# A change to a kernel

A Trainium2 kernel in raw Bass. Each change is traced through the code before it is run; then its result is given, and at the end why.

## The inputs

The reference program's inputs, by name, type and shape:

~~~text
x: float32 [1, 256, 1024]
ctx_4096: float32 [1, 4096, 1024]
L0_xattn_Wq: float32 [1024, 4096]
L0_xattn_Wk: float32 [1024, 512]
L0_xattn_Wv: float32 [1024, 512]
L0_xattn_Wo: float32 [4096, 1024]
L0_attn_qkv_w: float32 [12288, 1024]
L0_attn_out_w: float32 [1024, 4096]
L0_attn_gate_w: float32 [4096, 1024]
L0_attn_norm_w: float32 [4096]
L0_ffn_A: float32 [4, 16, 1024]
L0_ffn_B: float32 [4, 1024, 16]
L0_ffn_Wr: float32 [4, 1024]
~~~

## The kernel

This version passes the check below. Parts that the changes do not touch are left out, as marked.

~~~python
from contextlib import ExitStack
import numpy as np
import concourse.bass as bass
from concourse import mybir
F32 = mybir.dt.float32
F32R = mybir.dt.float32r
ALU = mybir.AluOpType
ACT = mybir.ActivationFunctionType
AX = mybir.AxisListType
P = 128
HIDDEN = 1024
KT = HIDDEN // P
TOK = 256
QT = TOK // P
# ... lines 15 to 17 left out
HEADS = 32
D = 128
# ... lines 20 to 23 left out
BANK = 512
CCHUNK = 512
NCHUNK = CTX // CCHUNK
EXPERTS = 4
LORA = 16
ER = EXPERTS * LORA
class Alloc:
    def __init__(self, nc, ctx, prefix):
        self.nc, self.ctx, self.prefix = nc, ctx, prefix
    def sb(self, name, shape, dt=F32):
        return self.ctx.enter_context(self.nc.sbuf_tensor(self.prefix + name, shape, dt))
    def ps(self, name, shape, dt=F32):
        return self.ctx.enter_context(self.nc.psum_tensor(self.prefix + name, shape, dt))
    def sem(self, name):
        return self.ctx.enter_context(self.nc.semaphore(self.prefix + name))
def f32(ap):
    return ap.bitcast(F32)
def carve(region, col, *shape):
    names = "abcd"[:len(shape)]
    return region[:, col:col + int(np.prod(shape))].rearrange(
        f"p ({' '.join(names)}) -> p {' '.join(names)}", **dict(zip(names, shape)))
class Shared:
    def __init__(self, a):
        self.r = [a.sb(f"split{i}", [P, KV], F32R) for i in range(2)]
        self.f = a.sb("full", [P, KV])
        self.stage = a.sb("stage", [P, 2 * PIECE])
def three_pass(pe, out, w_hi, w_lo, m_hi, m_lo, first, last):
    pe.matmul(out, w_hi, m_hi, start=first, stop=False)
    pe.matmul(out, w_hi, m_lo, start=False, stop=False)
    return pe.matmul(out, w_lo, m_hi, start=False, stop=last)
class LayerNorm:
    def __init__(self, a, x_sb, h, turned, hT_hi, hT_lo, ident):
        self.x_sb, self.h, self.turned = x_sb, h, turned
        self.hT_hi, self.hT_lo, self.ident = hT_hi, hT_lo, ident
# ... lines 58 to 69 left out
        self.lo_ready = a.sem("ln_lo_ready")
    def dve_rows(self, dve, t):
        step = 9 * t
        one = slice(t, t + 1)
        for half in range(2):
            dve.bn_stats(self.stats[:, t, half, :], self.x_sb[:, t, half * 512:(half + 1) * 512]).then_inc(self.small, 1)
# ... lines 76 to 82 left out
        dve.tensor_tensor(self.t0[:, one], self.r0[:, one], self.r0[:, one], ALU.mult).then_inc(self.small, 1)
        dve.wait_ge(self.small, step + 6)
        dve.tensor_tensor(self.t0[:, one], self.t0[:, one], self.ve[:, one], ALU.mult).then_inc(self.small, 1)
        dve.wait_ge(self.small, step + 7)
        dve.tensor_scalar(self.t0[:, one], self.t0[:, one], -0.5, 1.5, ALU.mult, ALU.add).then_inc(self.small, 1)
        dve.wait_ge(self.small, step + 8)
        dve.tensor_tensor(self.rstd[:, one], self.r0[:, one], self.t0[:, one], ALU.mult).then_inc(self.small, 1)
        dve.wait_ge(self.small, step + 9)
        dve.tensor_scalar(self.h[:, t, :], self.x_sb[:, t, :], self.mv[:, t, 0:1], self.rstd[:, one],
                          ALU.subtract, ALU.mult).then_inc(self.h_ready, 1)
# ... lines 93 to 101 left out
    def act_hi(self, act):
        for b in range(KT // 2):
            act.wait_ge(self.turned_ready, b + 1)
            act.activation(self.hT_hi[:, 2 * b:2 * b + 2, :], self.turned[:, 2 * b:2 * b + 2, :],
                           ACT.Copy).then_inc(self.hi_ready, 1)
    def dve_lo(self, dve):
        for b in range(KT // 2):
            dve.wait_ge(self.hi_ready, b + 1)
            dve.tensor_tensor(self.hT_lo[:, 2 * b:2 * b + 2, :], self.turned[:, 2 * b:2 * b + 2, :],
                              f32(self.hT_hi[:, 2 * b:2 * b + 2, :]), ALU.subtract).then_inc(self.lo_ready, 1)
def project_keys_values(nc, x, ctxT, wk, wv, x_sb, hT_hi, hT_lo, ident, kT_dram, v_dram, shared):
    with ExitStack() as ctx:
# ... lines 114 to 125 left out
        v_ps = a.ps("v_ps", [P, CCHUNK // P, BANK])
# ... lines 127 to 138 left out
        v_ready = a.sem("v_ready")
# ... lines 140 to 145 left out
        def load(sp, c):
            sp.dma_start(c_raw[:, :, :], ctxT[bass.ds(c, 1)].rearrange("c p k n -> p (c k) n")).then_inc(c_in, 16)
# ... lines 148 to 209 left out
        def copy_values(dve, c, tiles):
            dve.wait_ge(v_stored, 16 * (c + 1))
            for t in range(tiles):
                dve.wait_ge(v_ready, VT * c + t + 1)
                dve.tensor_copy(v_out[:, :, t, :], v_ps[:, t, :].rearrange("p (g d) -> p g d", d=D)).then_inc(v_copied, 1)
# ... lines 215 to 251 left out
        def values(pe, c, hi, lo, tiles, t0=0):
            for t in range(t0, tiles):
# ... lines 254 to 258 left out
                last.then_inc(v_ready, 1)
        @block.tensor
        def _(pe):
# ... lines 262 to 285 left out
            pe.wait_ge(ln.lo_ready, KT // 2)
# ... lines 287 to 289 left out
PIECES = 4
PIECE = KV // PIECES
# ... lines 292 to 304 left out
def cross_attention(nc, wq, kT_dram, v_dram, hT_hi, hT_lo, ident, ones, oT_dram, shared, proj):
    with ExitStack() as ctx:
# ... lines 307 to 313 left out
        w_hi = a.sb("w_hi", [P, KT, D], F32R)
        w_lo = a.sb("w_lo", [P, KT, D], F32R)
# ... lines 316 to 320 left out
        neg_max = a.sb("neg_max", [P, 2, QT])
        sums = a.sb("sums", [P, 2, QT, PIECES])
        total = a.sb("total", [P, QT])
        inverse = a.sb("inverse", [P, QT])
        diag = a.sb("diag", [P, TOK])
        scale_rows = a.sb("scale_rows", [P, TOK])
        o_out = [a.sb(f"o_out{i}", [P, TOK]) for i in range(2)]
        s_ps = a.ps("s_ps", [P, NS, BANK])
        t_ps = a.ps("t_ps", [P, 2, 2, TOK])
        o_ps = a.ps("o_ps", [P, 2, TOK])
        m_ps = a.ps("m_ps", [P, 2, TOK])
        piece_asked = a.sem("piece_asked")
        piece_in = [a.sem(f"piece_in{i}") for i in range(2)]
        piece_hi = a.sem("piece_hi")
        piece_lo = a.sem("piece_lo")
        w_in = a.sem("w_in")
# ... lines 337 to 345 left out
        turned = a.sem("turned")
        pT_hi_ready = a.sem("pT_hi_ready")
        pT_lo_ready = a.sem("pT_lo_ready")
        pv_done = a.sem("pv_done")
        sum_ready = a.sem("sum_ready")
        diag_ready = a.sem("diag_ready")
# ... lines 352 to 358 stand in the diff
                for u in range(2):
                    kv_head_slot(eng, g, GROUP * g + u, u, last)
                with eng.Fori(1, GROUP // 2 - 1) as i:
# ... lines 362 to 365 left out
            with eng.Fori(0, KVH - 1) as g:
# ... lines 367 to 370 left out
        def ahead(n, par, j):
            return (n, par, j + LAG) if j + LAG < PAIRS else (n + 1, 1 - par, j + LAG - PAIRS)
# ... lines 373 to 375 left out
        def load_weight(sp, n):
            sp.wait_ge(w_lo_ready, n + 1)
            sp.dma_start(w_raw[:, :, :], wq[bass.ds(n, 1)].rearrange("h p k d -> p (h k) d")).then_inc(w_in, 16)
        def load_piece(sp, g, i):
            sp.wait_ge(piece_lo, 2 * PIECES * g + i + 1)
            sp.sem_inc(piece_asked, 1)
            source = (kT_dram[bass.ds(g, 1)].rearrange("g p n -> (g p) n") if i < PIECES else
                      v_dram[bass.ds(g, 1)].rearrange("g p t d -> (g p) (t d)"))
            c0 = i % PIECES * PIECE
            sp.dma_start(stage[i % 2][:, :], source[:, c0:c0 + PIECE]).then_inc(piece_in[i % 2], 16)
        def store_o(sp, n, par):
            sp.wait_ge(o_ready, n + 2)
            sp.dma_start(oT_dram[bass.ds(n, 1)].rearrange("h p n -> (h p) n"), o_out[par][:, :]).then_inc(o_stored[par], 16)
        def sync_slot(sp, g, n, u, last):
            if flags(u, last)[1]:
                load_weight(sp, n + 2)
            if not last and u == GROUP - 2:
                for i in range(PIECES):
# ... lines 394 to 397 left out
            if last and u == GROUP - 1:
                sp.wait_ge(s_ready, NU * HEADS)
                sp.wait_ge(turned, PAIRS * (HEADS - 1))
                sp.wait_ge(piece_lo, 2 + 2 * PIECES * KVH)
                for par in range(2):
                    sp.wait_ge(o_stored[par], 16 * (HEADS // 2))
# ... lines 404 to 407 left out
        def _(sp):
            for par in range(2):
                sp.sem_inc(o_stored[par], 16)
# ... lines 411 to 414 left out
            load_piece(sp, 0, 4)
            load_piece(sp, 0, 5)
# ... lines 417 to 424 stand in the diff
            if not first and i < PIECES:
                act.wait_ge(s_ready, NU * (GROUP * g - 1) + UPR + -(-end // BANK))
            if not first and i >= PIECES:
                act.wait_ge(pv_done, NPT + PAIRS * (GROUP * g - 1) + -(-end // (2 * P)))
            to = (kT_hi if i < PIECES else v_hi)[:, end - PIECE:end]
            act.activation(to, stage[i % 2][:, :], ACT.Copy).then_inc(piece_hi, 1)
        def act_weight(act, n):
            act.wait_ge(w_in, 16 * (n + 1))
            act.wait_ge(q_ready, n + 1)
            act.activation(w_hi[:, :, :], w_raw[:, :, :], ACT.Copy).then_inc(w_hi_ready, 1)
        def act_query(act, n):
            act.wait_ge(q_ready, n + 2)
            act.activation(qT_hi[:, :], m_ps[:, 0, :], ACT.Copy).then_inc(q_hi_ready, 1)
# ... lines 438 to 442 left out
        def act_turned(act, n, par, j):
            act.wait_ge(turned, PAIRS * n + j + 1)
            act.wait_ge(pv_done, pt_free(n, j))
            act.activation(pT_hi[j % NPT][:, :, :], t_ps[:, (par * PAIRS + j) % 2, :, :],
                           ACT.Copy).then_inc(pT_hi_ready, 1)
        def act_slot(act, g, n, u, last):
            par = u % 2
            has_next, has_after = flags(u, last)
            for j in range(PAIRS):
# ... lines 452 to 461 left out
                if j == 10:
                    act.wait_ge(spread, n + 1)
                    act.activation(scale_rows[:, :], m_ps[:, 1, :], ACT.Copy).then_inc(spread_copied, 1)
# ... lines 465 to 492 left out
        def pool_piece(pool, g, i):
            pool.wait_ge(piece_hi, 2 * PIECES * g + i + 1)
            at = slice(i % PIECES * PIECE, (i % PIECES + 1) * PIECE)
            hi, lo = (kT_hi, kT_lo) if i < PIECES else (v_hi, v_lo)
            pool.tensor_tensor(lo[:, at], stage[i % 2][:, :], f32(hi[:, at]), ALU.subtract).then_inc(piece_lo, 1)
        def pool_weight(pool, n):
            pool.wait_ge(w_hi_ready, n + 1)
            pool.tensor_tensor(w_lo[:, :, :], w_raw[:, :, :], f32(w_hi[:, :, :]), ALU.subtract).then_inc(w_lo_ready, 1)
# ... lines 501 to 527 left out
        def dve_scores(dve, n, par, k):
            qt, c0, width = UNITS[k]
            dve.wait_ge(s_ready, NU * n + k + 1)
            dve.tensor_scalar(rows[par][qt][:, c0:c0 + width], s_ps[:, (par * NU + k) % NS, 0:width], SCALE, None,
                              ALU.mult, ALU.max, accum_out=maxima[:, par, qt, k % UPR:k % UPR + 1]).then_inc(s_drained, 1)
# ... lines 533 to 536 left out
        def dve_inverse(dve, n, par):
# ... lines 538 to 542 left out
            for qt in range(QT):
                dve.tensor_scalar(diag[:, qt * P:(qt + 1) * P], ident[:, :], inverse[:, qt:qt + 1], None,
                                  ALU.mult).then_inc(diag_ready, 1)
        def dve_turned(dve, n, par, j):
            dve.wait_ge(pT_hi_ready, PAIRS * n + j + 1)
            dve.tensor_tensor(pT_lo[j % NPT][:, :, :], t_ps[:, (par * PAIRS + j) % 2, :, :],
                              f32(pT_hi[j % NPT][:, :, :]), ALU.subtract).then_inc(pT_lo_ready, 1)
        def dve_output(dve, n, par):
            dve.wait_ge(spread_copied, n + 2)
            dve.wait_ge(o_stored[par], 8 * (n - par) + 16)
            dve.wait_ge(pv_done, NPT + PAIRS * (n + 1))
            dve.tensor_tensor(o_out[par][:, :], o_ps[:, par, :], scale_rows[:, :], ALU.mult).then_inc(o_ready, 1)
        def dve_slot(dve, g, n, u, last):
            par = u % 2
            has_next, has_after = flags(u, last)
            for j in range(PAIRS):
                if j == PAIRS - 1:
                    dve_output(dve, n, par)
                if has_next or j + LAG < PAIRS:
                    dve_turned(dve, *ahead(n, par, j))
# ... lines 563 to 570 left out
        def _(dve):
            dve.sem_inc(s_drained, NS)
            dve.sem_inc(pT_lo_ready, 2)
            dve.sem_inc(o_ready, 1)
# ... lines 575 to 599 left out
        def pe_turn(pe, n, par, j):
# ... lines 601 to 603 left out
            for t in range(2):
                at = slice((2 * j + t) * P, (2 * j + t + 1) * P)
# ... lines 606 to 608 left out
            last.then_inc(turned, 1)
        def pe_values(pe, g, n, par, j):
            if g is not None and (j == 0 or piece_of(2 * P * (j + 1)) > piece_of(2 * P * j)):
                pe.wait_ge(piece_lo, 2 + 2 * PIECES * g + PIECES + piece_of(2 * P * (j + 1)) + 1)
            if j == 0:
                pe.wait_ge(o_ready, n + 1)
            pe.wait_ge(pT_lo_ready, 2 + PAIRS * n + j + 1)
            for t in range(2):
                at = slice((2 * j + t) * P, (2 * j + t + 1) * P)
# ... lines 618 to 620 left out
        def pe_slot(pe, g, n, u, last):
            par = u % 2
            has_next, has_after = flags(u, last)
            for j in range(PAIRS):
# ... lines 625 to 631 left out
                if j == 8:
                    pe.wait_ge(diag_ready, QT * (n + 1))
                    pe.matmul(m_ps[:, 1, :], ones[:, :], diag[:, :], start=True, stop=True).then_inc(spread, 1)
# ... lines 635 to 652 left out
HP = 2
STEPS = HEADS // HP
class Projection:
    def __init__(self, a, srcT_dram, w, raw, s_raw, even):
        self.srcT_dram, self.w = srcT_dram, w
        self.w_raw = [raw[:, i] for i in range(2)]
# ... lines 659 to 664 stand in the diff
        for tiles, tile in zip((self.w_hi, self.w_lo, self.s_hi, self.s_lo), odd):
            tiles.append(tile)
    def load(self, sp, s, par):
        sp.dma_start(self.w_raw[par], self.w[bass.ds(HP * s, HP)].rearrange("h p n -> p h n")).then_inc(self.step_in[par], 16)
        sp.dma_start(self.s_raw[par], self.srcT_dram[bass.ds(HP * s, HP)].rearrange("h p n -> p h n")).then_inc(self.step_in[par], 16)
    def high(self, act, s, par):
        act.wait_ge(self.step_in[par], 16 * (s - par) + 32)
        act.activation(self.w_hi[par], self.w_raw[par], ACT.Copy).then_inc(self.hi_ready, 1)
        act.activation(self.s_hi[par], self.s_raw[par], ACT.Copy).then_inc(self.hi_ready, 1)
    def low(self, eng, s, par):
# ... lines 675 to 681 stand in the diff
        turned = a.ps("turned", [P, KT, TOK])
        ln = LayerNorm(a, x_sb, h, turned, hT_hi, hT_lo, ident)
        row_scale = a.sb("row_scale", [P, QT])
# ... lines 685 to 689 left out
        small = a.sem("small")
        root_ready = a.sem("root_ready")
        mm_done = a.sem("mm_done")
# ... lines 693 to 707 stand in the diff
                meanwhile(pool)
        @block.scalar
        def _(act):
            proj.high(act, 1, 1)
            if norm is not None:
                act.wait_ge(small, 1)
                act.activation(root[:, :], ve[:, :], ACT.Sqrt).then_inc(root_ready, 1)
            with act.Fori(1, STEPS // 2) as i:
# ... lines 716 to 722 left out
        def _(dve):
            proj.low(dve, 1, 1)
            if norm is not None:
                dve.wait_ge(summed, 1)
                dve.tensor_scalar(ve[:, :], turned[:, 0, 0:QT], 1.0 / (HEADS * D), EPS, ALU.mult, ALU.add).then_inc(small, 1)
# ... lines 728 to 730 left out
                dve.tensor_tensor(t0[:, :], r0[:, :], r0[:, :], ALU.mult).then_inc(small, 1)
                dve.wait_ge(small, 3)
                dve.tensor_tensor(t0[:, :], t0[:, :], ve[:, :], ALU.mult).then_inc(small, 1)
                dve.wait_ge(small, 4)
                dve.tensor_scalar(t0[:, :], t0[:, :], -0.5, 1.5, ALU.mult, ALU.add).then_inc(small, 1)
                dve.wait_ge(small, 5)
                dve.tensor_tensor(row_scale[:, :], r0[:, :], t0[:, :], ALU.mult).then_inc(small, 1)
# ... lines 738 to 742 left out
            for t in range(QT):
                dve.wait_ge(y_ready, t + 1)
                y = y_ps[:, t, :, :].rearrange("p a b -> p (a b)")
                if norm is None:
                    dve.tensor_tensor(x_sb[:, t, :], y, x_sb[:, t, :], ALU.add).then_inc(x_ready, 1)
                else:
                    dve.scalar_tensor_tensor(out=x_sb[:, t, :], in0=y, scalar=row_scale[:, t:t + 1],
                                             in1=x_sb[:, t, :], op0=ALU.mult, op1=ALU.add).then_inc(x_ready, 1)
# ... lines 751 to 754 left out
        def part(pe, par, h, t, first, last):
            tok = slice(t * P, (t + 1) * P)
# ... lines 757 to 761 left out
        def step(pe, s, par, first=False):
            pe.wait_ge(proj.lo_ready, 2 * s + 2)
# ... lines 764 to 768 left out
        def _(pe):
            if norm is not None:
                square_sum, ones = norm
# ... lines 772 to 782 left out
            pe.wait_ge(proj.lo_ready, 2 * STEPS)
# ... lines 784 to 789 left out
HPAIRS = HEADS // 2
class PairWeights:
    def __init__(self, a, w_qk, w_gv):
        self.w = (w_qk, w_gv)
        self.raw = [a.sb(f"raw{i}", [P, KT, 4 * D]) for i in range(2)]
        self.hi = [a.sb(f"hi{i}", [P, KT, 4 * D], F32R) for i in range(2)]
        self.lo = [a.sb(f"lo{i}", [P, KT, 4 * D], F32R) for i in range(2)]
        self.arrived = [a.sem(f"arrived{i}") for i in range(2)]
        self.hi_ready = [a.sem(f"hi_ready{i}") for i in range(2)]
# ... lines 799 to 807 stand in the diff
                               ALU.subtract).then_inc(self.lo_ready[part], 1)
def linear_attention(nc, weights, decay, norm_w, hT_hi, hT_lo, zT_dram, square_sum, proj, shared):
    with ExitStack() as ctx:
        a = Alloc(nc, ctx, "la_")
        w_hi, w_lo, raw = weights.hi, weights.lo, weights.raw
        norm = a.sb("norm", [P, HEADS])
        dec = a.sb("dec", [P, 2, TOK])
        gate = a.sb("gate", [P, 2, TOK])
        sig_qk = carve(shared.f, 0, 2, 2, TOK)
        qk = carve(shared.f, 4 * TOK, 2, 2, TOK)
        m = carve(shared.f, 8 * TOK, 2, QT, TOK)
        sig_v = carve(shared.f, 12 * TOK, QT, 2 * D)
        v = carve(shared.f, 12 * TOK + 4 * D, QT, 2 * D)
        qk_hi = carve(shared.r[0], 0, 2, 2, TOK)
        qk_lo = carve(shared.r[0], 4 * TOK, 2, 2, TOK)
        m_hi = carve(shared.r[0], 8 * TOK, 2, QT, TOK)
        m_lo = carve(shared.r[0], 12 * TOK, 2, QT, TOK)
        v_hi = carve(shared.r[1], 0, QT, 2 * D)
        v_lo = carve(shared.r[1], 4 * D, QT, 2 * D)
        squares = a.sb("squares", [P, 2, TOK])
        z = a.sb("z", [P, 2, TOK])
        qk_ps = a.ps("qk_ps", [P, 2, 2, TOK])
        g_ps = a.ps("g_ps", [P, 2, TOK])
        v_ps = a.ps("v_ps", [P, QT, 2 * D])
        a_ps = a.ps("a_ps", [P, 2, QT, TOK])
        o_ps = a.ps("o_ps", [P, 2, TOK])
        norm_in = a.sem("norm_in")
        w_in, w_hi_ready, w_lo_ready = weights.arrived, weights.hi_ready, weights.lo_ready
# ... lines 836 to 841 left out
        g_ready = a.sem("g_ready")
        gate_ready = a.sem("gate_ready")
        v_ready = a.sem("v_ready")
        v_sig = a.sem("v_sig")
        v_done = a.sem("v_done")
# ... lines 847 to 850 left out
        m_hi_ready = a.sem("m_hi_ready")
        m_lo_ready = a.sem("m_lo_ready")
        o_ready = a.sem("o_ready")
# ... lines 854 to 860 stand in the diff
        def load_decay(sp, p):
            sp.dma_start(dec[:, :, :], decay[bass.ds(p, 1)].rearrange("g p h n -> p (g h) n")).then_inc(dec_in, 16)
        def store_z(sp, p):
            sp.wait_ge(z_ready, 2 * p + 4)
            sp.dma_start(zT_dram[bass.ds(2 * p, 2)].rearrange("h p n -> p h n"), z[:, :, :]).then_inc(z_stored, 16)
        @block.sync
        def _(sp):
            sp.sem_inc(z_stored, 16)
            sp.dma_start(norm[:, :], norm_w).then_inc(norm_in, 16)
            load_decay(sp, 0)
            for part in range(2):
                sp.wait_ge(w_lo_ready[part], 1)
                weights.load(sp, part, 1)
            with sp.Fori(1, HPAIRS - 1) as p:
# ... lines 875 to 879 left out
                weights.load(sp, 1, p + 1)
                store_z(sp, p - 1)
            sp.wait_ge(m_ready, 4 * (HPAIRS - 1))
            load_decay(sp, HPAIRS - 1)
            sp.wait_ge(qk_ready, HEADS)
            sp.wait_ge(z_stored, 16 * (HPAIRS - 1))
            for step in range(2):
# ... lines 887 to 893 stand in the diff
            for h in range(2):
                pool.memset(f32(m_hi[:, h, 1, 0:P]), 0.0).then_inc(zeroed, 1)
                pool.memset(f32(m_lo[:, h, 1, 0:P]), 0.0).then_inc(zeroed, 1)
            def add_squares(p):
                pool.wait_ge(sq_ready, p + 2)
                pool.wait_ge(sq_added, p + 1)
                pool.tensor_tensor(square_sum[:, :, :], square_sum[:, :, :], squares[:, :, :], ALU.add).then_inc(sq_added, 1)
            with pool.Fori(0, HPAIRS - 1) as p:
                add_squares(p)
# ... lines 903 to 909 stand in the diff
                act.wait_ge(qk_ready, 2 * p + h + 1)
                act.activation(sig_qk[:, h, :, :], qk_ps[:, h, :, :], ACT.Sigmoid).then_inc(qk_sig, 1)
# ... lines 912 to 925 stand in the diff
                for jt, at in parts:
                    act.activation(m_hi[:, h, jt, at], m[:, h, jt, at], ACT.Copy).then_inc(m_hi_ready, 1)
        def act_squares(act, p):
            act.wait_ge(o_ready, p + 1)
            act.wait_ge(sq_added, p + 1)
# ... lines 931 to 950 stand in the diff
            proj.high(act, 0, 0)
            act_decayed(act, HPAIRS - 1)
            act_squares(act, HPAIRS - 1)
        def dve_split(dve, part, p):
            dve.wait_ge(w_hi_ready[part], p + 1)
            dve.tensor_tensor(w_lo[part][:, :, :], raw[part][:, :, :], f32(w_hi[part][:, :, :]),
                              ALU.subtract).then_inc(w_lo_ready[part], 1)
        def dve_qk(dve, p):
            for h in range(2):
                dve.wait_ge(qk_sig, 2 * p + h + 1)
                dve.tensor_tensor(qk[:, h, :, :], qk_ps[:, h, :, :], sig_qk[:, h, :, :], ALU.mult).then_inc(qk_done, 1)
# ... lines 962 to 964 left out
        def dve_v(dve, p):
            dve.wait_ge(v_sig, p + 1)
            dve.tensor_tensor(v[:, :, :], v_ps[:, :, :], sig_v[:, :, :], ALU.mult).then_inc(v_done, 1)
            dve.wait_ge(v_hi_ready, p + 1)
            dve.tensor_tensor(v_lo[:, :, :], v[:, :, :], f32(v_hi[:, :, :]), ALU.subtract).then_inc(v_lo_ready, 1)
        def dve_decayed(dve, p):
            dve.wait_ge(dec_in, 16 * (p + 1))
            for h in range(2):
                dve.wait_ge(a_ready, 2 * p + h + 1)
                for jt, at in parts:
                    dve.tensor_tensor(m[:, h, jt, at], a_ps[:, h, jt, at], dec[:, h, 0:TOK - jt * P], ALU.mult).then_inc(m_ready, 1)
            for h in range(2):
                dve.wait_ge(m_hi_ready, 4 * p + 2 * h + 2)
                for jt, at in parts:
                    dve.tensor_tensor(m_lo[:, h, jt, at], m[:, h, jt, at], f32(m_hi[:, h, jt, at]), ALU.subtract).then_inc(m_lo_ready, 1)
        def dve_z(dve, p):
            dve.wait_ge(sq_ready, p + 2)
            dve.wait_ge(gate_ready, p + 1)
            dve.wait_ge(z_stored, 16 * (p + 1))
            for h in range(2):
                dve.scalar_tensor_tensor(out=z[:, h, :], in0=gate[:, h, :], scalar=norm[:, bass.ds(2 * p + h, 1)],
                                         in1=o_ps[:, h, :], op0=ALU.mult, op1=ALU.mult).then_inc(z_ready, 1)
# ... lines 987 to 995 left out
        def _(dve):
            dve.sem_inc(z_ready, 2)
# ... lines 998 to 1013 left out
        def pe_qk(pe, p, wait=True):
            pe.wait_ge(w_lo_ready[0], p + 1)
            for h in range(2):
                if wait:
                    pe.wait_ge(qk_done, 2 * p + h - 1)
# ... lines 1019 to 1039 stand in the diff
                for jt in range(QT):
                    key = slice(jt * P, (jt + 1) * P)
                    last = three_pass(pe, a_ps[:, h, jt, :], qk_hi[:, h, 1, key], qk_lo[:, h, 1, key],
                                      qk_hi[:, h, 0, :], qk_lo[:, h, 0, :], True, True)
                last.then_inc(a_ready, 1)
        def pe_values(pe, p):
# ... lines 1046 to 1051 stand in the diff
                    f = slice(h * D, (h + 1) * D)
                    last = three_pass(pe, o_ps[:, h, :], v_hi[:, jt, f], v_lo[:, jt, f], m_hi[:, h, jt, :],
                                      m_lo[:, h, jt, :], jt == 0, jt == QT - 1)
# ... lines 1055 to 1068 stand in the diff
    LORA_SCALE = 16.0 / float(np.sqrt(16.0))
    with ExitStack() as ctx:
        a = Alloc(nc, ctx, "mix_")
        lm = a.sb("lm", [P, QT, EXPERTS + ER])
        beaten = a.sb("beaten", [P, QT, EXPERTS, EXPERTS])
        rank = a.sb("rank", [P, QT, EXPERTS])
        chosen = a.sb("chosen", [P, QT, EXPERTS])
        neg_max = a.sb("neg_max", [P, QT])
        e = a.sb("e", [P, QT, EXPERTS])
        ec = a.sb("ec", [P, QT, EXPERTS])
        total = a.sb("total", [P, QT])
        inverse = a.sb("inverse", [P, QT])
        gates = a.sb("gates", [P, QT, EXPERTS])
        gm = a.sb("gm", [P, QT, ER])
        gmT = a.sb("gmT", [ER, TOK])
        res = a.sb("res", [P, QT, HIDDEN])
        lm_ps = a.ps("lm_ps", [P, QT, BANK])
        gmT_ps = a.ps("gmT_ps", [ER, TOK])
        y_ps = a.ps("y_ps", [P, QT, 2, BANK])
        lm_ready = a.sem("lm_ready")
        lm_copied = a.sem("lm_copied")
        small = a.sem("small")
        exp_ready = a.sem("exp_ready")
        gm_ready = a.sem("gm_ready")
        turned = a.sem("turned")
        gmT_ready = a.sem("gmT_ready")
        y_ready = a.sem("y_ready")
        res_ready = a.sem("res_ready")
        stored = a.sem("stored")
        block = ctx.enter_context(nc.Block())
        @block.sync
        def _(sp):
            for t in range(QT):
                sp.wait_ge(res_ready, t + 1)
                sp.dma_start(out[t], res[:, t, :]).then_inc(stored, 16)
            sp.wait_ge(stored, 16 * QT)
        @block.tensor
        def _(pe):
            pe.wait_ge(w_in, 32)
            for t in range(QT):
                for k in range(KT):
                    last = pe.matmul(lm_ps[:, t, 0:EXPERTS + ER], hT[:, k, t * P:(t + 1) * P], wra[:, k, :],
                                     start=k == 0, stop=k == KT - 1)
            last.then_inc(lm_ready, 1)
            pe.wait_ge(gm_ready, QT * EXPERTS)
            for t in range(QT):
                last = pe.transpose(gmT_ps[:, t * P:(t + 1) * P], gm[:, t, :], ident[:, :])
            last.then_inc(turned, 1)
            pe.wait_ge(gmT_ready, 1)
            for t in range(QT):
                for b in range(2):
                    last = pe.matmul(y_ps[:, t, b, :], gmT[:, t * P:(t + 1) * P], wb[:, b * BANK:(b + 1) * BANK],
                                     start=True, stop=True)
                last.then_inc(y_ready, 1)
        @block.scalar
        def _(act):
            act.wait_ge(small, 1)
            for t in range(QT):
                act.activation(e[:, t, :], lm[:, t, 0:EXPERTS], ACT.Exp, bias=neg_max[:, t:t + 1]).then_inc(exp_ready, 1)
            act.wait_ge(turned, 1)
            act.activation(gmT[:, :], gmT_ps[:, :], ACT.Copy).then_inc(gmT_ready, 1)
        @block.vector
        def _(dve):
            dve.memset(beaten[:, :, :, :], 0.0).then_inc(lm_copied, 1)
            dve.wait_ge(lm_ready, 1)
            dve.tensor_copy(lm[:, :, :], lm_ps[:, :, 0:EXPERTS + ER]).then_inc(lm_copied, 1)
            dve.wait_ge(lm_copied, 2)
            dve.tensor_reduce(neg_max[:, :], lm[:, :, 0:EXPERTS], AX.X, ALU.max, negate=True).then_inc(small, 1)
            count = 1
            for t in range(QT):
                for j in range(EXPERTS):
                    for rows, op in ((slice(j + 1, EXPERTS), ALU.is_le), (slice(0, j), ALU.is_lt)):
                        if rows.start < rows.stop:
                            dve.tensor_scalar(beaten[:, t, rows, j], lm[:, t, rows], lm[:, t, j:j + 1], None, op).then_inc(small, 1)
                            count += 1
            dve.wait_ge(small, count)
            dve.tensor_reduce(rank[:, :, :], beaten[:, :, :, :], AX.X, ALU.add).then_inc(small, 1)
            dve.wait_ge(small, count + 1)
            dve.tensor_scalar(chosen[:, :, :], rank[:, :, :], 2.0, None, ALU.is_lt).then_inc(small, 1)
            dve.wait_ge(small, count + 2)
            dve.wait_ge(exp_ready, QT)
            dve.tensor_tensor(ec[:, :, :], e[:, :, :], chosen[:, :, :], ALU.mult).then_inc(small, 1)
            dve.wait_ge(small, count + 3)
            dve.tensor_reduce(total[:, :], ec[:, :, :], AX.X, ALU.add).then_inc(small, 1)
            dve.wait_ge(small, count + 4)
            dve.reciprocal(inverse[:, :], total[:, :]).then_inc(small, 1)
            dve.wait_ge(small, count + 5)
            for t in range(QT):
                dve.tensor_scalar(gates[:, t, :], ec[:, t, :], inverse[:, t:t + 1], LORA_SCALE,
                                  ALU.mult, ALU.mult).then_inc(small, 1)
            dve.wait_ge(small, count + 5 + QT)
            for t in range(QT):
                for x in range(EXPERTS):
                    r = slice(x * LORA, (x + 1) * LORA)
                    dve.tensor_scalar(gm[:, t, r], lm[:, t, EXPERTS + r.start:EXPERTS + r.stop], gates[:, t, x:x + 1],
                                      None, ALU.mult).then_inc(gm_ready, 1)
            for t in range(QT):
                dve.wait_ge(y_ready, t + 1)
                dve.tensor_tensor(res[:, t, :], y_ps[:, t, :, :].rearrange("p a b -> p (a b)"), x_sb[:, t, :],
                                  ALU.add).then_inc(res_ready, 1)
def perceiver_layer(nc, x, ctxT, wk, wv, wq, wo, w_qk, w_gv, decay, norm_w, w_out, w_router_a, w_b, out):
    kT_dram = nc.dram_tensor("kT_scratch", (KVH, D, KV), F32, kind="Internal").ap()
    v_dram = nc.dram_tensor("v_scratch", (KVH, P, KVT, D), F32, kind="Internal").ap()
    oT_dram = nc.dram_tensor("oT_scratch", (HEADS, D, TOK), F32, kind="Internal").ap()
    zT_dram = nc.dram_tensor("zT_scratch", (HEADS, D, TOK), F32, kind="Internal").ap()
    with ExitStack() as ctx:
        a = Alloc(nc, ctx, "")
        ident = a.sb("ident", [P, P])
        ones = a.sb("ones", [P, P])
        x_sb = a.sb("x_sb", [P, QT, HIDDEN])
        shared = Shared(a)
        s_raw = carve(shared.stage, 0, 2, HP, TOK)
        zero_done = a.sem("zero_done")
        with ExitStack() as setup, nc.Block() as block:
            @block.gpsimd
            def _(pool):
                pool.memset(ones[:, :], 1.0)
                pool.memset(ident[:, :], 0.0).then_inc(zero_done, 1)
# ... lines 1187 to 1190 left out
        wo_proj = Projection(Alloc(nc, ctx, "wo_p_"), oT_dram, wo, carve(shared.f, 0, 2, HP, HIDDEN), s_raw,
                             (carve(r1, 0, HP, HIDDEN), carve(r1, HP * HIDDEN, HP, HIDDEN),
                              carve(r0, 0, HP, TOK), carve(r0, HP * TOK, HP, TOK)))
        with ExitStack() as inner:
            b = Alloc(nc, inner, "x_")
            hT_hi = b.sb("hT_hi", [P, KT, TOK], F32R)
            hT_lo = b.sb("hT_lo", [P, KT, TOK], F32R)
            project_keys_values(nc, x, ctxT, wk, wv, x_sb, hT_hi, hT_lo, ident, kT_dram, v_dram, shared)
            cross_attention(nc, wq, kT_dram, v_dram, hT_hi, hT_lo, ident, ones, oT_dram, shared, wo_proj)
        square_sum = a.sb("square_sum", [P, 2, TOK])
# ... lines 1201 to 1214 stand in the diff
                               carve(r1, 8 * D, HP, TOK), carve(r1, 8 * D + HP * TOK, HP, TOK)))
        linear_attention(nc, weights, decay, norm_w, hT_hi, hT_lo, zT_dram, square_sum, out_proj, shared)
        out_proj.set_odd((carve(r0, 0, HP, HIDDEN), carve(r0, HP * HIDDEN, HP, HIDDEN),
                          carve(r1, 8 * D + 2 * HP * TOK, HP, TOK), carve(r1, 8 * D + 3 * HP * TOK, HP, TOK)))
        wra = a.sb("wra", [P, KT, EXPERTS + ER])
        wb = a.sb("wb", [ER, HIDDEN])
        hT = a.sb("hT", [P, KT, TOK])
        mix_in = a.sem("mix_in")
# ... lines 1223 to 1229 stand in the diff
    factor = 1.0 - layer / (layers - 1 + 1e-05) + 1e-05
    slope = (2.0 ** (-8.0 / HEADS)) ** (np.arange(HEADS) + 1.0) * factor
    dist = np.arange(TOK)[None, :] - np.arange(P)[:, None]
    table = np.where(dist >= 0, np.exp(-slope[:, None, None] * np.maximum(dist, 0)), 0.0)
    return np.ascontiguousarray(table.reshape(HPAIRS, 2, P, TOK).transpose(0, 2, 1, 3)).astype(np.float32)
def kernel(x, ctx_4096, L0_xattn_Wq, L0_xattn_Wk, L0_xattn_Wv, L0_xattn_Wo, L0_attn_qkv_w, L0_attn_out_w,
# ... lines 1236 to 1238 left out
    def turned(w):
        return np.asarray(w).T.reshape(KT, P, -1).transpose(1, 0, 2)
    qkv = turned(L0_attn_qkv_w).reshape(P, KT, HPAIRS, 2, 3, D)
    gate = turned(L0_attn_gate_w).reshape(P, KT, HPAIRS, 2, D)
# ... lines 1243 to 1268 left out
~~~

## The check

Each version is built for the chip and then run in the instruction-level simulator with its race detector on. The run must end, and the outputs must be finite and agree with the reference within bounds. A version can fail by a data race, a semaphore race, a deadlock, NaN or inf, wrong values, a read of memory that it has not written, or a refusal by the build. The simulator fills memory that was never written with NaN and refuses most reads of bytes that still belong to an earlier tile.

## Change 1, to the kernel above

~~~diff
--- before.py
+++ after.py
@@ -352,7 +352,7 @@
         spread = a.sem("spread")
         spread_copied = a.sem("spread_copied")
         o_ready = a.sem("o_ready")
-        o_stored = [a.sem(f"o_stored{i}") for i in range(2)]
+        o_stored = proj.stored
         block = ctx.enter_context(nc.Block())
         def slots(eng, kv_head_slot):
             def kv_head(g, last):
@@ -417,8 +417,6 @@
             load_piece(sp, 0, 6)
             load_piece(sp, 0, 7)
             slots(sp, sync_slot)
-            for par in range(2):
-                sp.wait_ge(o_stored[par], 16 * (HEADS // 2 + 1))
         def act_piece(act, g, i, first=False):
             act.wait_ge(piece_in[i % 2], 16 * (PIECES * g + i // 2 + 1))
             end = (i % PIECES + 1) * PIECE
@@ -659,6 +657,7 @@
         self.s_raw = [s_raw[:, i] for i in range(2)]
         self.w_hi, self.w_lo, self.s_hi, self.s_lo = [[tile] for tile in even]
         self.step_in = [a.sem(f"step_in{i}") for i in range(2)]
+        self.stored = [a.sem(f"stored{i}") for i in range(2)]
         self.hi_ready = a.sem("hi_ready")
         self.lo_ready = a.sem("lo_ready")
     def set_odd(self, odd):
@@ -675,7 +674,7 @@
         eng.wait_ge(self.hi_ready, 2 * s + 2)
         eng.tensor_tensor(self.w_lo[par], self.w_raw[par], f32(self.w_hi[par]), ALU.subtract).then_inc(self.lo_ready, 1)
         eng.tensor_tensor(self.s_lo[par], self.s_raw[par], f32(self.s_hi[par]), ALU.subtract).then_inc(self.lo_ready, 1)
-def project_out(nc, name, proj, x_sb, h, hT_hi, hT_lo, ident, norm=None, prefetch=None, meanwhile=None):
+def project_out(nc, name, proj, x_sb, h, hT_hi, hT_lo, ident, stores, prefetch, norm=None, meanwhile=None):
     with ExitStack() as ctx:
         a = Alloc(nc, ctx, name)
         y_ps = a.ps("y_ps", [P, QT, 2, BANK])
@@ -693,15 +692,23 @@
         y_ready = a.sem("y_ready")
         x_ready = a.sem("x_ready")
         block = ctx.enter_context(nc.Block())
+        def load(sp, s, par):
+            sp.wait_ge(proj.lo_ready, 2 * s - 2)
+            proj.load(sp, s, par)
         @block.sync
         def _(sp):
-            if prefetch is not None:
-                prefetch(sp)
-            with sp.Fori(1, STEPS // 2) as i:
+            for i, ahead in enumerate(prefetch):
+                load(sp, 2 * i + 2, 0)
+                ahead(sp)
+                load(sp, 2 * i + 3, 1)
+            with sp.Fori(1 + len(prefetch), STEPS // 2 - 1) as i:
                 for par in range(2):
-                    s = 2 * i + par
-                    sp.wait_ge(proj.lo_ready, 2 * s - 2)
-                    proj.load(sp, s, par)
+                    load(sp, 2 * i + par, par)
+            for sem, count in zip(proj.stored, stores):
+                if count:
+                    sp.wait_ge(sem, 16 * (count + 1))
+            for par in range(2):
+                load(sp, STEPS - 2 + par, par)
         if meanwhile is not None:
             @block.gpsimd
             def _(pool):
@@ -799,9 +806,12 @@
         self.lo_ready = [a.sem(f"lo_ready{i}") for i in range(2)]
     def load(self, sp, part, p):
         sp.dma_start(self.raw[part][:, :, :], self.w[part][bass.ds(p, 1)].rearrange("h p k n -> p (h k) n")).then_inc(self.arrived[part], 16)
+    def load_half(self, sp, part, half):
+        at = slice(half * KT // 2, (half + 1) * KT // 2)
+        sp.dma_start(self.raw[part][:, at, :], self.w[part][0, :, at, :]).then_inc(self.arrived[part], 16)
     def first_pair(self, pool):
         for part in range(2):
-            pool.wait_ge(self.arrived[part], 16)
+            pool.wait_ge(self.arrived[part], 32)
             pool.tensor_copy(self.hi[part][:, :, :], self.raw[part][:, :, :]).then_inc(self.hi_ready[part], 1)
             pool.wait_ge(self.hi_ready[part], 1)
             pool.tensor_tensor(self.lo[part][:, :, :], self.raw[part][:, :, :], f32(self.hi[part][:, :, :]),
@@ -854,7 +864,7 @@
         sq_ready = a.sem("sq_ready")
         sq_added = a.sem("sq_added")
         z_ready = a.sem("z_ready")
-        z_stored = a.sem("z_stored")
+        z_stored = proj.stored[0]
         zeroed = a.sem("zeroed")
         block = ctx.enter_context(nc.Block())
         parts = ((0, slice(0, TOK)), (1, slice(P, TOK)))
@@ -887,7 +897,6 @@
                 proj.load(sp, step, step)
             store_z(sp, HPAIRS - 2)
             store_z(sp, HPAIRS - 1)
-            sp.wait_ge(z_stored, 16 * (HPAIRS + 1))
         @block.gpsimd
         def _(pool):
             pool.memset(square_sum[:, :, :], 0.0).then_inc(sq_added, 1)
@@ -903,7 +912,7 @@
             proj.low(pool, 0, 0)
             add_squares(HPAIRS - 1)
         def act_split(act, part, p):
-            act.wait_ge(w_in[part], 16 * (p + 1))
+            act.wait_ge(w_in[part], 16 * (p + 2))
             act.activation(w_hi[part][:, :, :], raw[part][:, :, :], ACT.Copy).then_inc(w_hi_ready[part], 1)
         def act_qk(act, p):
             for h in range(2):
@@ -912,14 +921,14 @@
             for h in range(2):
                 act.wait_ge(qk_done, 2 * p + h + 1)
                 act.activation(qk_hi[:, h, :, :], qk[:, h, :, :], ACT.Copy).then_inc(qk_hi_ready, 1)
-        def act_gate_v(act, p):
-            act.wait_ge(z_ready, 2 * p + 2)
-            act.wait_ge(g_ready, p + 1)
-            act.activation(gate[:, :, :], g_ps[:, :, :], ACT.Sigmoid).then_inc(gate_ready, 1)
+        def act_v_gate(act, p):
             act.wait_ge(v_ready, p + 1)
             act.activation(sig_v[:, :, :], v_ps[:, :, :], ACT.Sigmoid).then_inc(v_sig, 1)
             act.wait_ge(v_done, p + 1)
             act.activation(v_hi[:, :, :], v[:, :, :], ACT.Copy).then_inc(v_hi_ready, 1)
+            act.wait_ge(z_ready, 2 * p + 2)
+            act.wait_ge(g_ready, p + 1)
+            act.activation(gate[:, :, :], g_ps[:, :, :], ACT.Sigmoid).then_inc(gate_ready, 1)
         def act_decayed(act, p):
             for h in range(2):
                 act.wait_ge(m_ready, 4 * p + 2 * h + 2)
@@ -931,20 +940,20 @@
             act.activation(squares[:, :, :], o_ps[:, :, :], ACT.Square).then_inc(sq_ready, 1)
         def act_pair(act, p, prefetch):
             act_decayed(act, p - 1)
-            act.wait_ge(v_ready, p)
+            act.wait_ge(g_ready, p)
             act_split(act, 1, p)
             act_qk(act, p)
             act_squares(act, p - 1)
             if prefetch:
                 act.wait_ge(qk_ready, 2 * p + 2)
                 act_split(act, 0, p + 1)
-            act_gate_v(act, p)
+            act_v_gate(act, p)
         @block.scalar
         def _(act):
             act_qk(act, 0)
             act.wait_ge(qk_ready, 2)
             act_split(act, 0, 1)
-            act_gate_v(act, 0)
+            act_v_gate(act, 0)
             with act.Fori(1, HPAIRS - 1) as p:
                 act_pair(act, p, True)
             act_pair(act, HPAIRS - 1, False)
@@ -1019,21 +1028,21 @@
                 for part in range(2):
                     last = pe_features(pe, qk_ps[:, h, part, :], 0, 2 * h + part)
                 last.then_inc(qk_ready, 1)
-        def pe_gate_v(pe, p, wait=True):
+        def pe_v_gate(pe, p, wait=True):
             pe.wait_ge(w_lo_ready[1], p + 1)
+            if wait:
+                pe.wait_ge(v_done, p)
+            for t in range(QT):
+                for k in range(KT):
+                    tok = slice(t * P, (t + 1) * P)
+                    last = three_pass(pe, v_ps[:, t, :], hT_hi[:, k, tok], hT_lo[:, k, tok], w_hi[1][:, k, 2 * D:4 * D],
+                                      w_lo[1][:, k, 2 * D:4 * D], k == 0, k == KT - 1)
+            last.then_inc(v_ready, 1)
             if wait:
                 pe.wait_ge(gate_ready, p)
             for h in range(2):
                 last = pe_features(pe, g_ps[:, h, :], 1, h)
             last.then_inc(g_ready, 1)
-            if wait:
-                pe.wait_ge(v_done, p)
-            for t in range(QT):
-                for k in range(KT):
-                    tok = slice(t * P, (t + 1) * P)
-                    last = three_pass(pe, v_ps[:, t, :], hT_hi[:, k, tok], hT_lo[:, k, tok], w_hi[1][:, k, 2 * D:4 * D],
-                                      w_lo[1][:, k, 2 * D:4 * D], k == 0, k == KT - 1)
-            last.then_inc(v_ready, 1)
         def pe_scores(pe, p):
             for h in range(2):
                 pe.wait_ge(qk_lo_ready, 2 * p + h + 1)
@@ -1046,6 +1055,7 @@
             pe.wait_ge(v_lo_ready, p + 1)
             pe.wait_ge(z_ready, 2 * p + 2)
             pe.wait_ge(sq_ready, p + 1)
+            pe.wait_ge(zeroed, 4)
             for h in range(2):
                 pe.wait_ge(m_lo_ready, 4 * p + 2 * h + 2)
                 for jt in range(QT):
@@ -1055,14 +1065,13 @@
             last.then_inc(o_ready, 1)
         @block.tensor
         def _(pe):
-            pe.wait_ge(zeroed, 4)
             pe_qk(pe, 0, False)
-            pe_gate_v(pe, 0, False)
+            pe_v_gate(pe, 0, False)
             with pe.Fori(1, HPAIRS) as p:
                 pe_scores(pe, p - 1)
                 pe_qk(pe, p)
                 pe_values(pe, p - 1)
-                pe_gate_v(pe, p)
+                pe_v_gate(pe, p)
             pe_scores(pe, HPAIRS - 1)
             pe_values(pe, HPAIRS - 1)
 def lora_mixture(nc, wra, wb, w_in, hT, ident, x_sb, out):
@@ -1201,14 +1210,13 @@
         weights = PairWeights(Alloc(nc, ctx, "pair_"), w_qk, w_gv)
         hT_hi = a.sb("hT_hi", [P, KT, TOK], F32R)
         hT_lo = a.sb("hT_lo", [P, KT, TOK], F32R)
-        def first_pair(sp):
-            for part in range(2):
-                weights.load(sp, part, 0)
+        def first_pair(part, half):
+            return lambda sp: weights.load_half(sp, part, half)
         with ExitStack() as inner:
             b = Alloc(nc, inner, "wo_")
             wo_proj.set_odd([b.sb(f"odd{i}", [P, HP, n], F32R)[:, :, :] for i, n in enumerate((HIDDEN, HIDDEN, TOK, TOK))])
-            project_out(nc, "wo_", wo_proj, x_sb, carve(shared.f, 0, QT, HIDDEN), hT_hi, hT_lo, ident, prefetch=first_pair,
-                        meanwhile=weights.first_pair)
+            project_out(nc, "wo_", wo_proj, x_sb, carve(shared.f, 0, QT, HIDDEN), hT_hi, hT_lo, ident, (HEADS // 2, HEADS // 2),
+                        [first_pair(part, half) for part in range(2) for half in range(2)], meanwhile=weights.first_pair)
         raw, hi = [tile[0][:, :, :].rearrange("p k n -> p (k n)") for tile in (weights.raw, weights.hi)]
         out_proj = Projection(Alloc(nc, ctx, "lo_p_"), zT_dram, w_out, carve(raw, 0, 2, HP, HIDDEN), s_raw,
                               (carve(hi, 0, HP, HIDDEN), carve(hi, HP * HIDDEN, HP, HIDDEN),
@@ -1223,7 +1231,8 @@
         def mixture_weights(sp):
             sp.dma_start(wra[:, :, :], w_router_a).then_inc(mix_in, 16)
             sp.dma_start(wb[:, :], w_b).then_inc(mix_in, 16)
-        project_out(nc, "lo_", out_proj, x_sb, carve(shared.f, 0, QT, HIDDEN), hT, None, ident, norm=(square_sum, ones), prefetch=mixture_weights)
+        project_out(nc, "lo_", out_proj, x_sb, carve(shared.f, 0, QT, HIDDEN), hT, None, ident,
+                    (HPAIRS, 0), [mixture_weights], norm=(square_sum, ones))
         lora_mixture(nc, wra, wb, mix_in, hT, ident, x_sb, out)
 def decay_table():
     layer, layers = 1, 32
~~~

### Trace

1. Hunks in order.
- `o_stored = proj.stored`: the store semaphores of cross attention become the projection's.
- The final `sp.wait_ge(o_stored[par], 16 * (HEADS // 2 + 1))` is removed.
- `Projection` gains two `stored` semaphores.
- `project_out` takes `stores` and a `prefetch` list, and the sync loop is rewritten.
- `load_half` is new, and `first_pair` waits for 32.
- `z_stored = proj.stored[0]`, and its final wait is removed.
- `act_split` waits for `16 * (p + 2)`.
- Act and PE do V before the gate, and `act_pair` waits on `g_ready`.
- `zeroed` moves into `pe_values`.
- The two call sites change.

2. Does the sync loop load each step once? STEPS = 16. For wo, `prefetch` has 4 entries: i = 0..3 gives steps 2..9, `Fori(5, 7)` gives 10..13, and the tail gives 14 and 15. For lo, one entry gives 2 and 3, `Fori(2, 7)` gives 4..13, and the tail gives 14 and 15. Steps 0 and 1 come from the previous block. `wait_ge(proj.lo_ready, 2 * s - 2)` for s = 2 needs 2, which is low(0); for s = 15 it needs 28, which is low(13), the same parity. No step is missing or doubled.

3. Does a wo load read a head before its store has landed? Step s reads heads 2s and 2s+1, so steps 2..13 read heads 4..27. At the last slot sync waits for `o_stored[par] >= 16 * 16 = 256`. With 16 added at the start, that is 15 stores per parity, heads up to 28 and 29. Could head 30's partial increments stand in for head 28's? `dve_output` for n = 30 waits for 8·30 + 16 = 256 before `o_ready`, and store 30 waits on that, so head 28 has landed first. Steps 14 and 15 follow a wait for 16·17 = 272 on both parities. The DRAM side is ordered.

4. The same question for zT. `z_stored >= 240` is 14 stores, pairs 0..13, heads 0..27. Step 13 reads 26 and 27, exactly the last covered pair. Steps 14 and 15 wait for `16 * (HPAIRS + 1)` = 272, reached by 16 + 16 stores; the entry 0 skips `stored[1]`, which nobody increments. That holds.

5. Split first loads. Two halves add 32 to `arrived[part]`, and `first_pair` waits for the full 32. Pair p ≥ 1 adds 16, so the total is 16(p+2): p = 1 gives 48, p = 15 gives 272. KT//2 is 4, so the halves are 0:4 and 4:8 and cover raw. The printed source and destination slices agree in shape.

6. V before gate. Act writes `w_hi[1]` for p after `g_ready >= p`; on PE the gate matmuls are last and complete in program order, so the V matmuls are done too. PE overwrites `v_ps` after `v_done >= p` and `g_ps` after `gate_ready >= p`. `v_hi` of p is written after `v_ready` p+1, and PE issued `pe_values(p - 1)` before that V. Is there a cycle? Gate p waits for z of p-1, which needs `sq_ready` p+1 and `gate_ready` p; `act_squares(p - 1)` stands earlier in `act_pair`. At p = 0 `z_ready` already holds 2. The old order needed z(p-1) ahead of v(p) on DVE, and nothing in that half changed. No deadlock.

7. `zeroed`. The memsets touch `m_hi` and `m_lo` at jt = 1, columns 0:P. Only `three_pass` in `pe_values` reads them, and it now follows `pe.wait_ge(zeroed, 4)`. Scores read qk only.

8. Removed end waits: what else did they protect? A store reads its SBUF source until it completes. `o_out` and `z` are freed when their ExitStack closes, and now the block's last store, head 31's from `o_out` or pair 15's from `z`, can be in flight at that point. The Trainium skill's DMA page says that only the full completion count shows that a DMA has finished. The engine barrier at block end waits for none of sync's DMAs.

9. Lower case, z. After `weights` and `hT_*`, the base is B. linear_attention puts norm 128 B, dec, gate and squares 2048 each, so z is B+6272..B+8320. Next come wra (8·68·4 = 2176), wb 4096 up to B+6272, and hT B+6272..B+14464. The prefetch DMAs write wra and wb, ending exactly where z begins. hT is written by the LayerNorm after all projection steps, so after the 272 wait. This one closes by address and by order.

10. Upper case, o_out. Permanent SBUF: 512 + 512 + 8192 + shared. The carve of `shared.f` reaches 12·256 + 8·128 = 4096 columns, which suggests KV = 4096: r 32768, f 16384, stage 8192. The sum is 66560. Inner hT_hi and hT_lo take it to 82944. Lines 307 to 313 and 316 to 320 are left out. The names used imply v_hi and v_lo (32768), three more score rows (49152), w_raw, w_hi, w_lo (12288), qT (about 2048), and pT_hi and pT_lo at 4096 per NPT. That puts `o_out` near 181.5K + 4096·NPT bytes: about 190000 for NPT 2, 198000 for NPT 4.

11. What lies there next? square_sum 2048 brings 68608, six weight tiles 98304 bring 166912, hT pair 16384 bring 183296, and then the `odd` tiles: w_hi 183296..191488, w_lo ..199680, s_hi ..201728, s_lo ..203776. For NPT from 2 to 5 `o_out` falls inside them.

12. Who writes them first? `proj.high(act, 1, 1)` opens the Act stream of the wo block and waits only for `step_in[1] >= 32`; `proj.low(dve, 1, 1)` follows on `hi_ready`. The step 1 load reads heads 2 and 3 and depends on no last store. Sync's wait on `stored` now comes after loads 2..13 and is not in Act's or DVE's path. So the store of head 31 may read `o_out` while Act writes odd tiles over it. For head 31 the store is issued after `o_ready` reaches 33, at the very end of the block, and its fixed cost is about 2 µs. Nothing printed orders the two.

13. Weighing. Loop counts, semaphore totals, DRAM reads, the V and gate exchange and the zero fill all close. The open place is the freed `o_out` against the odd tiles, with no increment between them. The exact address rests on hidden lines, so a pass remains possible if the tiles miss each other. The forecast is a data race in SBUF between the last attention-output stores and the first odd-parity projection writes.

Verdict before the run: it fails with a data race (chance of passing: 40 in 100).

### Result

The version failed with a data race.

~~~text
RaceCondition: Single-core race (core 0)
WRITE(wo_odd2) without proper synchronization with prior op READ(xa_o_out1) that updates wo_p_stored1 to 272, but this WRITE only waited on wo_p_stored1 >= 256. The prior op is SDMA packets on HWDGE queue of SP (qSPDynamicHW) engines 0,1,2,3,4,5,6,7,8,9,10,11,12,13,14,15 (#149 on engine 0).
Prior Instruction I-1799 :  SP DMACopy wait:S[xa_o_ready]>=33 out=[dt.float32@oT_scratch_set+1015808:[[256, 128], [1, 256]]] in=[dt.float32@xa_o_out1_set:[[256, 128], [1, 256]]] queue=qSPDynamicHW mode=Copy oob_is_err=True cce_op=AluOpType.bypass single_packet=False ant_dge_precooked=True  update:S[wo_p_stored1]+=16
Current Instruction I-10043 : ACT Activation out=[dt.float32r@wo_odd2_set:[[512, 128], [1, 512]]] in=[dt.float32@stage_set+512:[[2176, 128], [1, 512]], 0, 1, 0] func=ActivationFunctionType.Copy  update:S[wo_p_hi_ready]++1
~~~

## Trying a fix

Step 12 found it: the read is I-1799, head 31's store from `xa_o_out1`, taking `wo_p_stored1` to 272; the write is Act's step 1 `s_hi`, `wo_odd2`, with only 256 behind it. Act needs the full counts before its first odd write; DVE then follows through `hi_ready`.

~~~diff
--- before.py
+++ after.py
@@ -716,4 +716,7 @@
         @block.scalar
         def _(act):
+            if norm is None:
+                for sem, count in zip(proj.stored, stores):
+                    act.wait_ge(sem, 16 * (count + 1))
             proj.high(act, 1, 1)
             if norm is not None:
~~~

Both waits are for 16 · 17 = 272, the final totals, so no increment is left over and no deadlock arises: both stores were issued before the block. Act's odd writes follow the last reads of `o_out`, and DVE's follow `hi_ready`. Sync still loads steps 2 to 13 without that wait. The second projection needs none: `z` meets only the late `hT`. The remaining risk is a fault in the linear-attention reordering that this one hid, which the trace makes unlikely. Chance of passing: 85 in 100.

The patched version passed the check.

The run confirms that Act's wait closes the race and that no later fault stops the check; the patched version was not run on a chip. It cures the fault. The forecast's "loads steps 2 to 13 without that wait" is false of the order: sync itself has no such wait ahead of them, but the load of step 3 needs `lo_ready` at 4, so `low(1)`, which follows Act's wait through `hi_ready`. Of the loads that sync issues in this block, only step 2 and the first half load can pass the stores.

## Why change 1 failed

A tile's bytes may be reused only after its last reader has finished. For a DMA its full completion count shows that, and a smaller count does not, as the Trainium skill's DMA page has it. Before the change, sync's closing wait for both full counts stood ahead of the freeing of `o_out`.

A chip is exposed too: a late read could send projection data to `oT_dram`. Whether timing ever allows the overlap is not run.

The trace in hindsight. Steps 8 and 12 decided it. The result settles the address doubt of step 13: the two tiles do overlap.

Step 10 is false in "which suggests KV = 4096": the message gives `stage` a row of 2176 columns, so PIECE is 1088 and KV is 4352. The permanent sum is therefore 70144 B, not 66560, and the later sums of step 10 inherit the error.

Step 11 inherits it as well: its "s_hi ..201728", which starts at 199680, should be 203264..205312. Its "For NPT from 2 to 5" rested on left-out tiles and a guess, as did the `o_out` address in step 10.

To carry over. When a change removes a DMA completion wait or moves it later, check whether the DMA's SBUF tile is freed before the wait, and whether every first write to a new tile on those bytes, by an engine or by a DMA, is still ordered after that DMA's access, directly or through another wait.
